# Causal differential attention followed by a gated feed-forward block

A Trainium2 kernel in raw Bass, and a series of changes to it. Each change is traced through the code, then its result is given.

`attention_steps` builds one list of steps, and each compute engine walks that list in its own queue; `with_lags` moves some kinds of step slightly later on Scalar and Vector. Tensor projects queries, keys and values, computes scores into the four banks of `S`, transposes the mixed probabilities and accumulates PV. Scalar computes the exponentials, while Vector and Pool form low-order halves so that products of split operands keep precision; Pool also computes the factors and most of the mixes. Work banks `T`, `R` and `O` are reused through `free_bank`, and small buffers such as `v_sum` rotate over slots. Counting semaphores such as `t_lo`, `r_free`, `kv_dve` and `v_lo` order the engines, with the awaited count taken from tables that number the steps.

## The inputs

The reference program's inputs, by name, type and shape:

~~~text
L0_attn_hidden_states: float32 [1, 2048, 256]
L0_attn_Wqkv_w: float32 [4096, 256]
L0_attn_Wqkv_b: float32 [4096]
L0_attn_lambda_q1: float32 [128]
L0_attn_lambda_k1: float32 [128]
L0_attn_lambda_q2: float32 [128]
L0_attn_lambda_k2: float32 [128]
L0_attn_subln_w: float32 [256]
L0_attn_out_w: float32 [256, 2048]
L0_attn_out_b: float32 [256]
L0_ffn_SU_ug: float32 [256]
L0_ffn_SU_dp: float32 [1024]
L0_ffn_Wscale_ug: float32 [2048]
L0_ffn_Wscale_dp: float32 [256]
L0_ffn_W_up: float32 [1024, 256]
L0_ffn_W_gate: float32 [1024, 256]
L0_ffn_W_down: float32 [256, 1024]
~~~

## The kernel

This version passes the check below. Parts that the changes do not touch are left out, as marked.

~~~python
import math
from contextlib import ExitStack
import concourse.bass as bass
from concourse import mybir
F32 = mybir.dt.float32
F32R = mybir.dt.float32r
ALU = mybir.AluOpType
ACT = mybir.ActivationFunctionType
X = mybir.AxisListType.X
P = 128
SEQ = 2048
HID = 256
D = 128
NQH = 16
NKH = 8
GROUPS = NKH // 2
INTER = 1024
JT = INTER // 128
TILES = SEQ // P
CT = HID // P
LAMBDA_INIT = 0.8 - 0.6 * math.exp(-0.3 * 1)
SCALE = float(D) ** -0.5
EPS = 1e-5
BANK = 512
QB = BANK // P
DUOS = TILES
ALL_DUOS = GROUPS * DUOS
CHUNKS = 5
NS = 4
E1_SLOTS = 2 * CHUNKS
E2_SLOTS = CHUNKS
PT_SLOTS = 3
MASKED = -1e30
LOWEST = -3e38
K_CHUNKS = SEQ // BANK
V_UNITS = TILES // 2
K_COL = NQH
SUBLN_COL = K_COL + NKH
WS_COL = SUBLN_COL + CT
SU_COL = WS_COL + 2 * JT
SUD_COL = SU_COL + CT
COLS = SUD_COL + JT
PAIR_ORDER = (3, 7, 4, 2, 5, 1, 6, 0)
LAST_ORDER = (0, 7, 1, 6, 2, 5, 3, 4)
HALVES = ('TSSTSSTPTSoQTPPPTO', 'TSTSSOSTPSoQTPPTP')
HEAD = {0: 'QVK', 1: 'SVSVSQVSVS', 2: 'SVSKSVSQVS', 3: 'TSTSSOSTPSoQTPPTP'}
TURN_OF_GROUP = {0: 'TSSTKSSTPKTSoKQTPPKPTO', 2: 'TSSTSSTPTSoQTPPPTOVV', 3: 'VTVSVTVSSOVSTVPSoQTPPTP',
                 27: 'TSTSSOSTPSoQTPPTPw', 28: 'TSSTSSTPTSoQTPPPTOk', 31: 'TSKTSSKOSTPKSoQTPKPTP'}
LAST_GROUP = {5: 'TSTSSOSTPSoQTPPTPH', 12: 'TSSTSSTPbTSoQTPPbPTO',
              13: 'TSTSSNOSTPSoNQTPPTP', 14: 'TSSTSSTPNTSoQTPPNPTO', 15: 'TSTSSNOSTPSfoNQTPPTP',
              16: 'TSSTSSTPNTSfoQTPPNPTO', 17: 'TSTSSNOSTPSfoQNTPPTP', 18: 'TSSTSSTPNTSfoQTPPNPTO',
              19: 'TSTSSbOSTPSoQTPbPTP', 20: 'TSSTSSTPTSfoQTPPPTO', 21: 'TSTSSNOSTPSfoNQTPPTP',
              22: 'TSSTSSTPNTSfoQTPPNPTO', 23: 'TSTSSNOSTPSfoNQTPPTP', 24: 'TSSTSSTPNbTSoQTPPNbPTO',
              25: 'TSTSSNOSTPSoQNTPPTP', 26: 'TSSTSSTPNTSfoQTPPNPTO', 27: 'TSTSSOSTPSfoQTPPTP',
              28: 'TSSTSSfTPbTSfoQTPPbPTO', 30: 'TSSTSSfTPTSfoQTPPPTO', 31: 'TSTSSfOSTPSfoQTPPTP'}
LAST_HALVES = ('UToTUPTUToOUP', 'UTUTOTUPUPTPO', 'UToTUTTUOoPUo')
DVE_MIXES = (3,)
EXPS_AT = {'PV': 2, 'OT': 0, 'QP': 0, 'T': 0, 'S': 2, 'OP': 2, 'N': 0, 'NA': 0, 'Z': 0, 'HAD': 0, 'FB': 0, 'FH': 0, 'F': 0}
FACTOR_LAG = 0
MIXES_A_STEP = 1
SCALAR_LAGS = {'K': 1, 'V': 1, 'QP': 0, 'OP': 0}
VECTOR_LAGS = {'PV': 1, 'T': 1, 'OT': 1, 'Z': 1, 'F': 1, 'WO': 1, 'K': 1, 'V': 1, 'X': 1, 'FH': 1, 'U': 1}
FFN_CHUNKS = SEQ // BANK
Z_COLS = (0, 3 * BANK, BANK, 2 * BANK)
def chunk_tiles(c):
    return (2 * c, 2 * c + 1, TILES - 2 - 2 * c, TILES - 1 - 2 * c)
def pair_of(u):
    return (LAST_ORDER if u // (DUOS // 2) == GROUPS - 1 else PAIR_ORDER)[u % (DUOS // 2)]
def chunk_blocks(i):
    n = i + 1
    k = -(-n // QB)
    return [n // k + (c < n % k) for c in range(k)]
def first_key(i, c):
    return P * sum(chunk_blocks(i)[:c])
def duo_chunks(d):
    out = []
    e = 2 * pair_of(d // 2) + d % 2
    for n, (i, s) in enumerate(sorted(((TILES - 1 - e, 0), (e, 1)))):
        blocks = chunk_blocks(i)
        for c, b in enumerate(blocks):
            out.append((2 * d + n, s, i, c, b * P, c + 1 == len(blocks)))
    assert len(out) == CHUNKS
    return out
def attention_steps():
    steps, exps_due, factors_due, mixes_due = [], [], [], []
    to_turn, to_project = [], []
    def emit(kind, what):
        n = len(steps)
        exps = [exps_due.pop(0)[0] for _ in range(EXPS_AT.get(kind, 1))
                if exps_due and exps_due[0][1] < n]
        factors = [f for f, at in factors_due if at <= n]
        factors_due[:] = [x for x in factors_due if x[1] > n]
        mixes = [mixes_due.pop(0) for _ in range(MIXES_A_STEP) if mixes_due]
        assert kind != "T" or what not in mixes + mixes_due
        steps.append((kind, what, exps, factors, mixes))
        for d, m, j in exps:
            if m == 1 and duo_chunks(d)[j][5]:
                factors_due.append((duo_chunks(d)[j][0], n + FACTOR_LAG))
        for o in factors:
            mixes_due.extend((o // 2, j) for j, ch in enumerate(duo_chunks(o // 2)) if ch[0] == o)
        if kind == "S":
            d, m, j = what
            o, last = duo_chunks(d)[j][0], duo_chunks(d)[j][5]
            if last:
                exps_due.extend(((d, m, jj), n) for jj, ch in enumerate(duo_chunks(d)) if ch[0] == o)
        if kind == "PV" and duo_chunks(what[0])[what[1]][5]:
            to_turn.append(duo_chunks(what[0])[what[1]][0])
        if kind == "OT":
            to_project.append(what)
        if kind == "OP" and what % (2 * DUOS) >= 2 * DUOS - 2 and what // (2 * DUOS) + 1 < GROUPS:
            emit("WO", (what // (2 * DUOS) + 1, next(ch[1] for ch in duo_chunks(what // 2) if ch[0] == what)))
    def pv_part(h):
        db = (h - 3) // 2 if h % 2 else (h - 4) // 2
        if not 0 <= db < ALL_DUOS:
            return []
        widths = [c[4] for c in duo_chunks(db)]
        cut = min(range(1, CHUNKS), key=lambda n: abs(sum(widths[:n]) - sum(widths[n:])))
        return [(db, j) for j in (range(cut) if h % 2 else range(cut, CHUNKS))]
    for kind, what in (("LN", 0), ("LN", 1), ("NX", 0), ("WK", 0), ("LN", 2), ("NX", 1), ("X", 0), ("X", 1), ("WQ", 0),
                       ("X", 2), ("X", 3), ("NX", 2), ("LN", 3), ("K", (0, 0, 0)), ("K", (0, 0, 1)), ("QP", (0, 1, 0)),
                       ("X", 4), ("X", 5), ("NX", 3), ("S", (0, 0, 0)), ("S", (0, 0, 1)), ("K", (0, 0, 2)),
                       ("QP", (0, 0, 0)), ("K", (0, 1, 0)), ("X", 6), ("X", 7), ("S", (0, 0, 2)), ("K", (0, 1, 1)),
                       ("QP", (0, 1, 1)), ("S", (0, 0, 3)), ("LAM", None), ("K", (0, 1, 2)), ("S", (0, 0, 4)),
                       ("QP", (0, 0, 1))):
        emit(kind, what)
    def norm_steps(c, parts):
        return [("NA", (c, half)) if part == "add" else ("N", (c, part, half)) for part in parts for half in range(2)]
    def turn_steps(c):
        return [("Z", (c, ct)) for ct in range(CT)]
    def fold_steps(n):
        return [("FH", n), ("FH", n + 1), ("F", n), ("F", n + 1)]
    keys, values = [], []
    norms = [x for c in range(2) for x in norm_steps(c, (0, 1, "add", 2, 3)) + turn_steps(c)]
# ... lines 134 to 145 left out
    def emit_gated():
        k, up = divmod(gated[0], 2)
        gated[0] += 1
        emit("U" if up else "G", k)
        if not up and k > 0:
            emit("HH", k - 1)
        if up:
            for what in with_gated.get(k, ()):
                emit(*what)
    for h in range(2 * ALL_DUOS + 3):
        d, m = divmod(h, 2)
        group, at = divmod(h, 2 * DUOS)
        scores = [("S", (d, m, j)) for j in range(CHUNKS)] if 0 < h < 2 * ALL_DUOS else []
        part = pv_part(h)
        turns, products = [("T", x) for x in part], [("PV", x) for x in part]
        extra = [("QP", (h // 4 + 1, h % 4 // 2, h % 2))] if h // 4 + 1 < ALL_DUOS // 2 else []
        if group == 0 and at == 0:
            keys.extend(("K", (0, km, K_CHUNKS - 1)) for km in range(2))
        if group < GROUPS and at == (0 if group == 0 else 2):
            values.extend(("V", (group, v)) for v in range(V_UNITS))
        if 0 < group < GROUPS and at == 0:
            keys.extend(("K", (group, 1, c)) for c in range(K_CHUNKS))
        if group + 1 < GROUPS and at == 2 * DUOS - 1:
            keys.extend(("K", (group + 1, 0, c)) for c in range(K_CHUNKS))
        split_q = [("WQ", group + 1)] if group + 1 < GROUPS else []
        split_k = [("WK", group + 1)] if group + 1 < GROUPS else []
        if d >= ALL_DUOS:
            pattern = LAST_HALVES[h - 2 * ALL_DUOS]
# ... lines 174 to 186 left out
                if to_project:
                    emit("OP", to_project.pop(0))
            elif what == "U":
                emit_gated()
            else:
                queue = {"T": turns, "S": scores, "P": products, "Q": extra, "K": keys, "V": values,
                         "w": split_q, "k": split_k, "N": norms, "f": folds, "H": hadamard, "b": added_up}[what]
                if queue:
                    emit(*queue.pop(0))
        if h == 3:
            for s in range(2):
                emit("WO", (0, s))
        for what in (*turns, *scores, *products, *keys, *extra):
            emit(*what)
        del keys[:]
        if at == 3:
            assert not values
    assert not (exps_due or factors_due or mixes_due or norms or folds or added_up)
    while to_turn or to_project:
        if to_turn:
            emit("OT", to_turn.pop(0))
        emit_gated()
        if to_project:
            emit("OP", to_project.pop(0))
    for c in range(FFN_CHUNKS):
        while gated[0] < 2 * JT * (c + 1):
            emit_gated()
# ... lines 214 to 225 left out
def with_lags(steps, lags):
    placed = []
    for n, (kind, what, exps, factors, mixes) in enumerate(steps):
        lag = lags.get(kind, 0)
        placed.append((n - 0.5, ("DUE", None, exps, [], [])))
        placed.append((n + lag + (0.25 if lag else 0), (kind, what, [], [], [])))
        placed.append((n + 0.5, ("DUE", None, [], factors, mixes)))
    return [step for _, step in sorted(placed, key=lambda p: p[0])]
def placer(nc, first, end=229344):
    at = [first]
    def place(name, shape, dt=F32):
        size = 4
        for n in shape[1:]:
            size *= n
        made = nc.alloc_sbuf_tensor_at(name, shape, dt, offset=at[0])
        at[0] += -(-size // 32) * 32
        assert at[0] <= end, (name, at[0])
        return made
    place.at = lambda: at[0]
    return place
def build(nc, hidden, w_qkv, w_o, cols, rows, lams, w_ug, w_d, out):
# ... lines 247 to 249 left out
    with ExitStack() as whole:
        def semaphores(stack, *names):
            return [stack.enter_context(nc.semaphore(n)) for n in names]
        whole.enter_context(nc.allow_non_contiguous_dma(reason="short columns of biases and scales"))
        S = [whole.enter_context(nc.psum_tensor(f"score_bank{b}", [P, BANK], F32)) for b in range(NS)]
        T = [whole.enter_context(nc.psum_tensor(f"turn_bank{b}", [P, BANK], F32)) for b in range(2)]
        O = whole.enter_context(nc.psum_tensor("sum_bank", [P, BANK], F32))
        R = whole.enter_context(nc.psum_tensor("proj_bank", [P, BANK], F32))
# ... lines 258 to 266 left out
        with ExitStack() as att:
# ... lines 268 to 317 left out
            def raw_w(f):
                return w_raw[:, f % 2, :].rearrange("p (ct n) -> p ct n", ct=CT)
# ... lines 320 to 322 left out
            def wug(f, co):
                return ((k_hi[:, co, 3 * BANK:], k_lo[:, co, 3 * BANK:]),
                        (v_hl[:, 12 + co, :], v_hl[:, 14 + co, :]),
                        (wq_hi[:, co, :], wq_lo[:, co, :]),
                        (v_hl[:, 10 + co, :], w3_lo[:, co, :]))[f]
# ... lines 328 to 346 left out
            def in_halves(jt, c):
                return jt >= 6 or (c % 2 == 1 and jt < 2)
            def h_source(c, jt, ap):
                return ap.rearrange("p (a n) -> p a n", a=2) if in_halves(jt, c) else ap
            def h_tile(c, jt, lo, tt):
                ap = h_of(c, jt)[lo]
                if in_halves(jt, c):
                    return ap[:, tt // 2, tt % 2 * P:(tt % 2 + 1) * P]
                return ap[:, tt * P:(tt + 1) * P]
# ... lines 356 to 422 left out
            WORK = (T[0], T[1], R, O)
# ... lines 424 to 441 left out
            def bank_for(*use):
                return WORK[bank_of[use]]
            def wait_mixed(eng, q):
                if q % CHUNKS in DVE_MIXES:
                    eng.wait_ge(p_dve, dve_mixed[q])
                else:
                    eng.wait_ge(p_pool, pool_mixed[q])
            def tile_of(o):
                return next(ch[1:3] for ch in duo_chunks(o // 2) if ch[0] == o)
            def s_use(d, m, j):
                return CHUNKS * (2 * d + m) + j
# ... lines 453 to 456 left out
            def last_value(tile):
                return max(CHUNKS * d + j for d in last_duos for j, ch in enumerate(duo_chunks(d))
                           if first_key(ch[2], ch[3]) + ch[4] > tile * P)
# ... lines 460 to 463 left out
            def q_cols(i):
                return (i % 2) * P
            def first_q_token(u, s):
                first = 2 * pair_of(u)
                return (TILES - 2 - first) * P if s == 0 else first * P
            block = att.enter_context(nc.Block())
            @block.sync
            def _(sp):
                sp.dma_start(x_in[:, 0:2, :], x_tiles[:, 0:2, :]).then_inc(x_landed[0], 16)
                sp.dma_start(x_in[:, 4:6, :], x_tiles[:, 4:6, :]).then_inc(x_landed[1], 16)
                sp.dma_start(w_raw[:, :, BANK:2 * BANK], w_qkv[0][:, :, BANK:2 * BANK]).then_inc(first_w_landed, 16)
                sp.dma_start(x_in[:, 8:12, :], x_tiles[:, 8:12, :]).then_inc(x_landed[2], 16)
                sp.dma_start(col[:, :], cols[:, :]).then_inc(cols_landed, 16)
                sp.dma_start(lam_in[:, :, :], lams.rearrange("(a k) d -> a k d", a=1).broadcast_to([P, 4, D]))\
                  .then_inc(lam_landed, 16)
                sp.dma_start(bv[:, :, :], rows[0:GROUPS, :].rearrange("(a g) d -> a g d", a=1)
                             .broadcast_to([P, GROUPS, HID])).then_inc(rows_landed, 16)
                sp.dma_start(out_b_row[:, :], rows[GROUPS:GROUPS + 1, :].broadcast_to([P, HID]))\
                  .then_inc(rows_landed, 16)
                for g in range(GROUPS):
                    if g > 0:
                        sp.wait_ge(w_lo, max(w_use["WO", (g - 1, s)] for s in range(2)) + 1)
                        sp.dma_start(w_raw[:, :, :], w_qkv[g]).then_inc(w_landed, 16)
                    sp.wait_ge(w_lo, max(w_use["WQ", g], w_use["WK", g]) + 1)
                    sp.dma_start(w_raw[:, 0, :], w_o[g]).then_inc(w_landed, 16)
                sp.wait_ge(r_free, r_use["OP", last_first_visit] + 1)
                sp.dma_start(wsd_row[:, :], rows[GROUPS + 1:GROUPS + 2, :].broadcast_to([P, HID]))\
                  .then_inc(wsd_landed, 16)
                def load_input(c):
                    a, b = chunk_tiles(c)[0], chunk_tiles(c)[2]
                    sp.dma_start(z[:, 0:2, :], x_tiles[:, a:a + 2, :]).then_inc(xr_landed, 16)
                    sp.dma_start(z[:, 2:4, :], x_tiles[:, b:b + 2, :]).then_inc(xr_landed, 16)
                sp.wait_ge(w_lo, max(w_use["WO", (GROUPS - 1, s)] for s in range(2)) + 1)
                for f in range(2):
                    sp.dma_start(raw_w(f), w_ug[f]).then_inc(raw_landed[f], 16)
                sp.wait_ge(kv_dve, last_value_split + 1)
                load_input(0)
                sp.wait_ge(t_full, t_use["Z", (0, 1)] + 1)
                load_input(1)
                sp.wait_ge(folded_ready, 2)
                sp.dma_start(raw_w(2), w_ug[2]).then_inc(raw_landed[2], 16)
                sp.wait_ge(folded_ready, 4)
                sp.dma_start(raw_w(3), w_ug[3]).then_inc(raw_landed[3], 16)
                sp.wait_ge(t_full, t_use["Z", (1, 1)] + 1)
                load_input(2)
                sp.wait_ge(t_full, last_turn[CHUNKS * (ALL_DUOS - 1) - 1] + 1)
                sp.dma_start(wd_a, w_d.rearrange("p (q n) -> p q n", q=4)).then_inc(wd_landed, 16)
                sp.wait_ge(t_full, t_use["Z", (2, 1)] + 1)
                load_input(3)
                for n in range(TILES):
                    sp.wait_ge(d_final, n + 1)
                    sp.dma_start(out_tiles[:, chunk_tiles(n // QB)[n % QB], :], d_out[:, n % 4, 0:HID])\
                      .then_inc(stored[n % 4], 16)
                for k in range(4):
                    sp.wait_ge(stored[k], 16 * (TILES // 4))
                sp.wait_ge(w_landed, 16 * 2 * GROUPS)
                sp.wait_ge(rows_landed, 32)
            @block.tensor
            def _(pe):
                def free_bank(*use):
                    last = before[use]
                    if last and last[0] in ("T", "OT", "Z", "F", "X"):
                        pe.wait_ge(t_lo, t_use[last] + 1)
                    elif last and last[0] in ("QP", "OP"):
                        pe.wait_ge(r_free, r_use[last] + 1)
                    elif last and last[0] in ("K", "V"):
                        pe.wait_ge(kv_dve, kv_use[last] + 1)
                    elif last and last[0] == "DN":
                        pe.wait_ge(d_sum_ready, last[1] + 1)
                    elif last:
                        pe.wait_ge(o_ready, last[1] + 1)
                    return bank_for(*use)
                def score_bank(k):
                    if k >= NS:
                        pe.wait_ge(s_act, k - NS + 1)
                        pe.wait_ge(s_dve, k - NS + 1)
                    return S[k % NS]
                pe.wait_ge(ident_ready, 1)
                for kind, what, *_ in steps:
                    if kind == "X":
                        q, ct = divmod(what, CT)
                        pe.wait_ge(xn_act, 2 * q + 2)
                        pe.wait_ge(xn_dve, 2 * q + 2)
                        bank = free_bank(kind, what)
                        for t in range(4):
                            mm = pe.transpose(bank[:, t * P:(t + 1) * P],
                                              x_in[:, 4 * q + t, ct * P:(ct + 1) * P], ident[:, :])
                        mm.then_inc(t_full, 1)
                    elif kind == "S":
                        d, m, j = what
                        _, s, i, c, w, _ = duo_chunks(d)[j]
                        key = first_key(i, c)
                        if d % 2 == 0:
                            pe.wait_ge(r_free, r_use["QP", (d // 2, s, m)] + 1)
                        if d % DUOS == 0:
                            pe.wait_ge(kv_dve, kv_use["K", (d // DUOS, m, (key + w - 1) // BANK)] + 1)
                        bank = score_bank(s_use(d, m, j))
                        at = q_cols(i)
# ... lines 562 to 566 left out
                        pe.matmul(bank[:, 0:w], qh, kl, start=False, stop=False)
                        pe.matmul(bank[:, 0:w], ql, kh, start=False, stop=True).then_inc(s_full, 1)
                    elif kind == "T":
                        d, j = what
# ... lines 571 to 573 left out
                        for b in range(w // P):
                            mm = pe.transpose(bank[:, b * P:(b + 1) * P],
                                              e1[:, q % E1_SLOTS, b * P:(b + 1) * P], ident[:, :])
                        mm.then_inc(t_full, 1)
                    elif kind == "PV":
                        d, j = what
                        o, _, i, c, w, _ = duo_chunks(d)[j]
                        q, first = CHUNKS * d + j, first_key(i, c) // P
                        if d % DUOS == 0:
                            pe.wait_ge(v_lo, n_v[d // DUOS, (first + w // P - 1) // 2] + 1)
                        bank = free_bank(kind, o) if c == 0 else bank_for(kind, o)
                        pe.wait_ge(t_lo, t_use["T", what] + 1)
                        for b in range(w // P):
                            kt = first + b
                            pe.matmul(bank[:, :], pT_hi[:, q % PT_SLOTS, b * P:(b + 1) * P], v_hl[:, kt, :],
                                      start=(kt == 0), stop=False)
                            mm = pe.matmul(bank[:, 0:HID], pT_lo[:, q % PT_SLOTS, b * P:(b + 1) * P],
                                           v_hl[:, kt, 0:HID], start=False, stop=(kt == i))
                        mm.then_inc(pv_done, 1)
                    elif kind == "K":
                        g, m, c = what
                        pe.wait_ge(w_lo, w_use["WK", g] + 1)
                        if g == 0:
                            pe.wait_ge(t_lo, t_use["X", CT * c + 1] + 1)
                        bank, n = free_bank(kind, what), 0
                        for ct in range(CT):
                            for w, x in ((wkv_hi, xT_hi), (wkv_hi, xT_lo), (wkv_lo, xT_hi)):
                                mm = pe.matmul(bank[:, :], w[:, ct, m * D:(m + 1) * D],
                                               x[:, ct, c * BANK:(c + 1) * BANK], start=(n == 0), stop=(n == 5))
                                n += 1
                        mm.then_inc(kv_full, 1)
                    elif kind == "V":
                        g, v = what
                        if g == 0:
                            pe.wait_ge(t_lo, t_use["X", CT * (v // 2) + 1] + 1)
                        bank = free_bank(kind, what)
                        for tt in range(2):
                            tok, n = (2 * v + tt) * P, 0
                            for ct in range(CT):
                                for x, w in ((xT_hi, wkv_hi), (xT_hi, wkv_lo), (xT_lo, wkv_hi)):
                                    mm = pe.matmul(bank[:, tt * HID:(tt + 1) * HID], x[:, ct, tok:tok + P],
                                                   w[:, ct, HID:2 * HID], start=(n == 0), stop=(n == 5))
                                    n += 1
                        mm.then_inc(kv_full, 1)
                    elif kind == "OT":
                        pe.wait_ge(o_ready, what + 1)
                        bank = free_bank(kind, what)
                        for et in range(CT):
                            mm = pe.transpose(bank[:, et * P:(et + 1) * P],
                                              o_sum[:, what % 2, et * P:(et + 1) * P], ident[:, :])
                        mm.then_inc(t_full, 1)
                    elif kind == "OP":
                        o, s = what, tile_of(what)[0]
                        if o % (2 * DUOS) < 2:
                            pe.wait_ge(w_lo, w_use["WO", (o // (2 * DUOS), s)] + 1)
                        bank = free_bank(kind, what)
                        pe.wait_ge(t_lo, t_use["OT", o] + 1)
                        n = 0
                        for et in range(CT):
                            for a, w in ((oT_hi, wo_hi), (oT_hi, wo_lo), (oT_lo, wo_hi)):
                                mm = pe.matmul(bank[:, 0:HID], a[:, o % 2, et * P:(et + 1) * P],
                                               w[:, s, et, :], start=(n == 0), stop=(n == 5))
                                n += 1
                        mm.then_inc(r_full, 1)
                    elif kind == "QP":
                        u, s, m = what
                        if u % (DUOS // 2) == 0:
                            pe.wait_ge(w_lo, w_use["WQ", 2 * u // DUOS] + 1)
                        head, tok = (2 * s + m) * D, first_q_token(u, s)
                        if u == 0:
                            pe.wait_ge(t_lo, t_use["X", CT * ((tok + HID - 1) // BANK) + 1] + 1)
                        bank, n = free_bank(kind, what), 0
                        for ct in range(CT):
                            for w, x in ((wq_hi, xT_hi), (wq_hi, xT_lo), (wq_lo, xT_hi)):
                                mm = pe.matmul(bank[:, 0:HID], w[:, ct, head:head + D],
                                               x[:, ct, tok:tok + HID], start=(n == 0), stop=(n == 5))
                                n += 1
                        mm.then_inc(r_full, 1)
                    elif kind == "F":
                        if what == 0:
# ... lines 654 to 659 left out
                    elif kind == "Z":
                        c, ct = what
                        pe.wait_ge(z_ready, QB * c + QB)
                        bank = free_bank(kind, what)
                        for t in range(QB):
                            mm = pe.transpose(bank[:, t * P:(t + 1) * P], z[:, t, ct * P:(ct + 1) * P], ident[:, :])
                        mm.then_inc(t_full, 1)
                    elif kind in ("G", "U"):
                        c, jt = divmod(what, JT)
                        up = kind == "U"
                        b = 2 * (what % 2) + up
                        if what < 2:
                            pe.wait_ge(s_act, last_score - (last_score - b) % NS + 1)
                        else:
                            pe.wait_ge(h_ready if up else g_act, what - 1)
                        if jt == 0 and not up:
                            pe.wait_ge(t_lo, t_use["Z", (c, 1)] + 1)
                        if c == 0 and jt % 2 == 0 and not up:
                            pe.wait_ge(t_lo, t_use["F", jt + 1] + 1)
                        at, n = 2 * (jt % 2) * P + up * P, 0
                        for ct in range(CT):
                            w_hi_part, w_lo_part = wug(jt // 2, ct)
                            for w, x in ((w_hi_part, xT_hi), (w_hi_part, xT_lo), (w_lo_part, xT_hi)):
                                mm = pe.matmul(S[b][:, :], w[:, at:at + P], x[:, ct, Z_COLS[c]:Z_COLS[c] + BANK],
                                               start=(n == 0), stop=(n == 5))
                                n += 1
                        mm.then_inc(u_full if up else g_full, 1)
                    elif kind == "DN":
                        c, tt = divmod(what, QB)
                        if tt == 0:
                            pe.wait_ge(h_lo_ready, JT * c + JT)
                        if what == 0:
                            pe.wait_ge(t_lo, t_use["F", 11] + 1)
                        bank = free_bank(kind, what)
                        for jt in range(JT):
                            pe.matmul(bank[:, :], h_tile(c, jt, 0, tt), wd_hl[:, jt, :], start=(jt == 0), stop=False)
                            mm = pe.matmul(bank[:, 0:HID], h_tile(c, jt, 1, tt), wd_hl[:, jt, 0:HID], start=False,
                                           stop=(jt == JT - 1))
                        mm.then_inc(d_full, 1)
            @block.scalar
            def _(act):
                def exponentials(exps):
                    for d, m, j in exps:
                        o, s, _, c, w, _ = duo_chunks(d)[j]
                        q, k = CHUNKS * d + j, s_use(d, m, j)
                        act.wait_ge(neg_ready, 4 * d + 2 * m + o % 2 + 1)
                        if m == 0 and q >= E1_SLOTS:
                            act.wait_ge(t_full, t_use["T", divmod(q - E1_SLOTS, CHUNKS)] + 1)
                        if m == 1 and q >= E2_SLOTS:
                            wait_mixed(act, q - E2_SLOTS)
                        e = e1[:, q % E1_SLOTS, 0:w] if m == 0 else e2[:, q % E2_SLOTS, 0:w]
                        act.activation(e, S[k % NS][:, 0:w], ACT.Exp, bias=negmx[:, d % 2, m, s:s + 1],
                                       accum_out=ssum[:, d % 4, s, m, c:c + 1]).then_inc(s_act, 1)
# ... lines 713 to 716 left out
                for kind, what, exps, _, _ in with_lags(steps, SCALAR_LAGS):
# ... lines 718 to 726 left out
                    elif kind == "PV":
                        d, j = what
                        o, _, _, _, _, last = duo_chunks(d)[j]
                        if last:
                            act.wait_ge(pv_done, CHUNKS * d + j + 1)
                            if o >= 2:
                                act.wait_ge(msq_ready, o - 1)
# ... lines 734 to 889 left out
            def _(dve):
# ... lines 891 to 903 left out
                for kind, what, _, factors, mixes in with_lags(steps, VECTOR_LAGS):
# ... lines 905 to 930 left out
                    elif kind == "PV":
                        d, j = what
                        o, _, _, _, _, last = duo_chunks(d)[j]
                        if last:
                            dve.wait_ge(o_half_ready, o + 1)
                            if o >= 2:
                                dve.wait_ge(t_full, t_use["OT", o - 2] + 1)
                                dve.wait_ge(msq_ready, o - 1)
                            dve.tensor_tensor(o_sum[:, o % 2, :], bank_for(kind, o)[:, 0:HID],
                                              o_half[:, o % 2, :], ALU.add).then_inc(o_ready, 1)
                    elif kind == "OT":
                        o, u = what, t_use[kind, what]
                        dve.wait_ge(t_hi, u + 1)
                        dve.tensor_tensor(oT_lo[:, o % 2, :], bank_for(kind, o)[:, 0:HID],
                                          oT_hi[:, o % 2, :].bitcast(F32), ALU.subtract).then_inc(t_lo, 1)
                    elif kind == "QP":
                        u, s, m = what
                        dve.wait_ge(r_hi, n_qp[what] + 1)
                        head = u // (DUOS // 2) * 4 + 2 * s + m
                        dve.scalar_tensor_tensor(out=q_lo[:, u % 2, s, m, :], in0=bank_for(kind, what)[:, 0:HID],
                                                 scalar=bq[:, head:head + 1],
                                                 in1=q_hi[:, u % 2, s, m, :].bitcast(F32),
                                                 op0=ALU.add, op1=ALU.subtract).then_inc(r_free, 1)
                    elif kind == "K":
                        g, m, c = what
                        dve.wait_ge(kv_act, kv_use[kind, what] + 1)
                        at, keys = K_COL + 2 * g + m, slice(c * BANK, (c + 1) * BANK)
                        dve.scalar_tensor_tensor(out=k_lo[:, m, keys], in0=bank_for(kind, what)[:, :],
                                                 scalar=col[:, at:at + 1], in1=k_hi[:, m, keys].bitcast(F32),
                                                 op0=ALU.add, op1=ALU.subtract).then_inc(kv_dve, 1)
                    elif kind == "V":
                        g, v = what
                        dve.wait_ge(kv_full, kv_use[kind, what] + 1)
                        if n_v[what] == 0:
                            dve.wait_ge(rows_landed, 32)
                        if n_v[what] >= 2:
                            dve.wait_ge(v_lo, n_v[what] - 1)
                        for tt in range(2):
                            ins = dve.tensor_tensor(v_sum[:, n_v[what] % 2, tt * HID:(tt + 1) * HID],
                                                    bank_for(kind, what)[:, tt * HID:(tt + 1) * HID],
                                                    bv[:, g, :], ALU.add)
                        ins.then_inc(kv_dve, 1)
                    elif kind == "OP":
                        o, u = what, r_use[kind, what]
                        _, i = tile_of(o)
                        dve.wait_ge(r_full, u + 1)
                        dve.wait_ge(rms_ready, o + 1)
                        dve.wait_ge(r_free, u)
                        so_far = out_b_row[:, :] if first_visit[o] else acc[:, i, :]
                        dve.scalar_tensor_tensor(out=acc[:, i, :], in0=bank_for(kind, o)[:, 0:HID],
                                                 scalar=rms[:, o % 4:o % 4 + 1], in1=so_far,
                                                 op0=ALU.mult, op1=ALU.add).then_inc(r_free, 1)
# ... lines 983 to 989 left out
                    elif kind == "X":
                        q, ct = divmod(what, CT)
                        dve.wait_ge(t_hi, t_use[kind, what] + 1)
                        dve.tensor_tensor(xT_lo[:, ct, q * BANK:(q + 1) * BANK], bank_for(kind, what)[:, :],
                                          xT_hi[:, ct, q * BANK:(q + 1) * BANK].bitcast(F32), ALU.subtract)\
                           .then_inc(t_lo, 1)
                    elif kind == "NX":
                        dve.wait_ge(rstd_ready, what + 1)
                        for t in range(4 * what + 2, 4 * what + 4):
                            dve.tensor_scalar(x_in[:, t, :], x_in[:, t, :], mv[:, t, 0:1], rstd[:, t:t + 1],
                                              ALU.subtract, ALU.mult).then_inc(xn_dve, 1)
                    elif kind == "WQ":
                        dve.wait_ge(w_hi, w_use[kind, what] + 1)
                        dve.scalar_tensor_tensor(out=wq_lo[:, :, :], in0=w_raw[:, :, 0:BANK], scalar=SCALE,
                                                 in1=wq_hi[:, :, :].bitcast(F32), op0=ALU.mult,
                                                 op1=ALU.subtract).then_inc(w_lo, 1)
                        if what == 0:
                            dve.wait_ge(cols_landed, 16)
                            dve.tensor_scalar(bq[:, :], col[:, 0:NQH], SCALE, None, ALU.mult).then_inc(b_ready, 1)
                            dve.tensor_scalar(subln_s[:, :], col[:, SUBLN_COL:SUBLN_COL + CT], 1.0 - LAMBDA_INIT,
                                              None, ALU.mult).then_inc(b_ready, 1)
                    elif kind == "WK":
                        dve.wait_ge(w_hi, w_use[kind, what] + 1)
                        dve.tensor_tensor(wkv_lo[:, :, :], w_raw[:, :, BANK:2 * BANK],
                                          wkv_hi[:, :, :].bitcast(F32), ALU.subtract).then_inc(w_lo, 1)
# ... lines 1015 to 1131 left out
            def _(pool):
                def factor(o):
                    d, s = o // 2, tile_of(o)[0]
                    pool.wait_ge(sums_ready, o + 1)
                    pool.tensor_tensor(inv_s2[:, d % 4, s:s + 1], s12[:, d % 4, s, 1:2], neg_one[:, :],
                                       ALU.pow).then_inc(ratio_step, 1)
                    pool.wait_ge(ratio_step, o + 1)
                    if o == 0:
                        pool.wait_ge(lam_ready, 1)
                    pool.tensor_scalar(ratio[:, d % 4, s:s + 1], s12[:, d % 4, s, 0:1],
                                       inv_s2[:, d % 4, s:s + 1], neg_lam[:, 0:1], ALU.mult, ALU.mult)\
                        .then_inc(ratio_ready, 1)
                def mix(d, j):
                    o, s, _, _, w, _ = duo_chunks(d)[j]
                    q = CHUNKS * d + j
                    a, b = e1[:, q % E1_SLOTS, 0:w], e2[:, q % E2_SLOTS, 0:w]
                    pool.wait_ge(ratio_ready, o + 1)
                    pool.tensor_scalar(b, b, ratio[:, d % 4, s:s + 1], 0.0, ALU.mult, ALU.add)\
                        .then_inc(e2_scaled, 1)
                    pool.wait_ge(e2_scaled, pool_mixed[q])
                    pool.tensor_tensor(a, a, b, ALU.add).then_inc(p_pool, 1)
                def norm(o):
                    d, s, c = o // 2, tile_of(o)[0], slice(o % 4, o % 4 + 1)
                    s1 = s12[:, d % 4, s, 0:1]
                    pool.wait_ge(msq_ready, o + 1)
                    pool.tensor_tensor(rms_a[:, c], s1, s1, ALU.mult).then_inc(rms_step, 1)
                    pool.wait_ge(rms_step, 2 * o + 1)
                    pool.tensor_scalar(rms_b[:, c], rms_a[:, c], EPS, msq[:, c], ALU.mult, ALU.add)\
                        .then_inc(rms_step, 1)
                    pool.wait_ge(rms_step, 2 * o + 2)
                    if o >= 4:
                        pool.wait_ge(r_free, r_use["OP", o - 4] + 1)
                    pool.tensor_tensor(rms[:, c], rms_b[:, c], half_neg[:, 0:1], ALU.pow)\
                        .then_inc(rms_ready, 1)
                pool.memset(ident[:, :], 0.0).then_inc(ident_base, 1)
                pool.memset(mask[:, :], 0.0).then_inc(ident_base, 1)
                pool.memset(half_neg[:, :], -0.5).then_inc(ident_base, 1)
# ... lines 1169 to 1171 left out
                                   base=0, pattern=[[-1, P]], channel_multiplier=1).then_inc(ident_ready, 1)
                pool.affine_select(out=mask[:, BANK - P:], in_=mask[:, BANK - P:], compare_op=ALU.is_ge,
                                   fill=MASKED, base=0, pattern=[[-1, P]], channel_multiplier=1)\
                    .then_inc(mask_ready, 1)
                for kind, what, _, factors, mixes in steps:
                    for o in factors:
                        factor(o)
                    if kind == "OT":
                        norm(what)
                    elif kind == "V":
                        g, v = what
                        pool.wait_ge(kv_act, kv_use[kind, what] + 1)
                        pool.tensor_tensor(v_hl[:, 2 * v:2 * v + 2, HID:2 * HID],
                                           v_sum[:, n_v[what] % 2, :].rearrange("p (t n) -> p t n", t=2),
                                           v_hl[:, 2 * v:2 * v + 2, 0:HID].bitcast(F32), ALU.subtract)\
                            .then_inc(v_lo, 1)
                    elif kind == "HAD":
                        pool.wait_ge(cols_landed, 16)
                        pool.tensor_scalar(su_s[:, :], col[:, SU_COL:SU_COL + CT], float(HID) ** -0.5, 0.0,
                                           ALU.mult, ALU.add).then_inc(scales_ready, 1)
                        pool.tensor_scalar(sud_s[:, :], col[:, SUD_COL:SUD_COL + JT], float(INTER) ** -0.5, 0.0,
                                           ALU.mult, ALU.add).then_inc(scales_ready, 1)
                        pool.wait_ge(kv_act, kv_use["V", (GROUPS - 1, V_UNITS - 1)] + 1)
                        pool.wait_ge(v_lo, GROUPS * V_UNITS)
                        grown = ident[:, :]
                        for stage in range(7):
# ... lines 1198 to 1209 left out
                    elif kind == "FB":
# ... lines 1211 to 1216 left out
                        pool.tensor_tensor(folded[:, co, :], raw_w(f)[:, 0, :], raw_w(f)[:, 1, :],
                                           ALU.subtract if co else ALU.add).then_inc(folded_ready, 1)
                    elif kind == "N" and what[1] % 2 == 0 and what[2] == 1:
                        c, part, _ = what
# ... lines 1221 to 1286 left out
_INS = ['hidden', 'w_qkv', 'w_o', 'cols', 'rows', 'lams', 'w_ug', 'w_d']
# ... lines 1288 to 1309 left out
def kernel(**inputs):
# ... lines 1311 to 1317 left out
    for name in _INS:
        a = _np.ascontiguousarray(laid[name])
        arrays[f"in_{name}_dram"] = a
        args.append(nc.dram_tensor(f"in_{name}_dram", a.shape, _mybir.dt.from_np(a.dtype), kind="ExternalInput").ap())
    out = nc.dram_tensor("out_0_dram", (1, SEQ, HID), _mybir.dt.float32, kind="ExternalOutput").ap()
# ... lines 1323 to 1326 left out
~~~

## The check

Each version is built for the chip and then run in the instruction-level simulator with its race detector on. The run must end, and the outputs must be finite and agree with the reference within bounds. A version can fail by a data race (a PSUM bank conflict among them), a semaphore race, a deadlock, NaN or inf, wrong values, a read of memory that it has not written, or a refusal by the build. The simulator fills memory that was never written with NaN and refuses most reads of bytes that still belong to an earlier tile.

## Change 1, to the kernel above

This one passes the check and is taken as given; a later change starts from it.

~~~diff
--- before.py
+++ after.py
@@ -83,6 +83,7 @@
     return out
 def attention_steps():
     steps, exps_due, factors_due, mixes_due = [], [], [], []
+    values_due = []
     to_turn, to_project = [], []
     def emit(kind, what):
         n = len(steps)
@@ -970,6 +971,13 @@
                                                     bank_for(kind, what)[:, tt * HID:(tt + 1) * HID],
                                                     bv[:, g, :], ALU.add)
                         ins.then_inc(kv_dve, 1)
+                    elif kind == "VL":
+                        g, v = what
+                        dve.wait_ge(kv_act, kv_use["V", what] + 1)
+                        dve.tensor_tensor(v_hl[:, 2 * v:2 * v + 2, HID:2 * HID],
+                                          v_sum[:, n_v[what] % 2, :].rearrange("p (t n) -> p t n", t=2),
+                                          v_hl[:, 2 * v:2 * v + 2, 0:HID].bitcast(F32), ALU.subtract)\
+                           .then_inc(v_lo, 1)
                     elif kind == "OP":
                         o, u = what, r_use[kind, what]
                         _, i = tile_of(o)
~~~

## Change 2, on top of change 1

~~~diff
--- before.py
+++ after.py
@@ -43,7 +43,7 @@
 PAIR_ORDER = (3, 7, 4, 2, 5, 1, 6, 0)
 LAST_ORDER = (0, 7, 1, 6, 2, 5, 3, 4)
 HALVES = ('TSSTSSTPTSoQTPPPTO', 'TSTSSOSTPSoQTPPTP')
-HEAD = {0: 'QVK', 1: 'SVSVSQVSVS', 2: 'SVSKSVSQVS', 3: 'TSTSSOSTPSoQTPPTP'}
+HEAD = {0: 'QVKV', 1: 'SVSVSVSQVS', 2: 'SVSSVSQS', 3: 'TSTSSOSTPSoQTPPTP'}
 TURN_OF_GROUP = {0: 'TSSTKSSTPKTSoKQTPPKPTO', 2: 'TSSTSSTPTSoQTPPPTOVV', 3: 'VTVSVTVSSOVSTVPSoQTPPTP',
                  27: 'TSTSSOSTPSoQTPPTPw', 28: 'TSSTSSTPTSoQTPPPTOk', 31: 'TSKTSSKOSTPKSoQTPKPTP'}
 LAST_GROUP = {5: 'TSTSSOSTPSoQTPPTPH', 12: 'TSSTSSTPbTSoQTPPbPTO',
@@ -59,7 +59,7 @@
 FACTOR_LAG = 0
 MIXES_A_STEP = 1
 SCALAR_LAGS = {'K': 1, 'V': 1, 'QP': 0, 'OP': 0}
-VECTOR_LAGS = {'PV': 1, 'T': 1, 'OT': 1, 'Z': 1, 'F': 1, 'WO': 1, 'K': 1, 'V': 1, 'X': 1, 'FH': 1, 'U': 1}
+VECTOR_LAGS = {'WK': 1, 'PV': 1, 'T': 1, 'OT': 1, 'Z': 1, 'F': 1, 'WO': 1, 'K': 1, 'V': 1, 'X': 1, 'FH': 1, 'U': 1}
 FFN_CHUNKS = SEQ // BANK
 Z_COLS = (0, 3 * BANK, BANK, 2 * BANK)
 def chunk_tiles(c):
@@ -104,6 +104,10 @@
             o, last = duo_chunks(d)[j][0], duo_chunks(d)[j][5]
             if last:
                 exps_due.extend(((d, m, jj), n) for jj, ch in enumerate(duo_chunks(d)) if ch[0] == o)
+        if kind == "V" and what[0] == 0:
+            values_due.append((what, n + 2))
+        elif values_due and values_due[0][1] <= n and kind != "VL":
+            emit("VL", values_due.pop(0)[0])
         if kind == "PV" and duo_chunks(what[0])[what[1]][5]:
             to_turn.append(duo_chunks(what[0])[what[1]][0])
         if kind == "OT":
@@ -117,12 +121,12 @@
         widths = [c[4] for c in duo_chunks(db)]
         cut = min(range(1, CHUNKS), key=lambda n: abs(sum(widths[:n]) - sum(widths[n:])))
         return [(db, j) for j in (range(cut) if h % 2 else range(cut, CHUNKS))]
-    for kind, what in (("LN", 0), ("LN", 1), ("NX", 0), ("WK", 0), ("LN", 2), ("NX", 1), ("X", 0), ("X", 1), ("WQ", 0),
-                       ("X", 2), ("X", 3), ("NX", 2), ("LN", 3), ("K", (0, 0, 0)), ("K", (0, 0, 1)), ("QP", (0, 1, 0)),
-                       ("X", 4), ("X", 5), ("NX", 3), ("S", (0, 0, 0)), ("S", (0, 0, 1)), ("K", (0, 0, 2)),
-                       ("QP", (0, 0, 0)), ("K", (0, 1, 0)), ("X", 6), ("X", 7), ("S", (0, 0, 2)), ("K", (0, 1, 1)),
-                       ("QP", (0, 1, 1)), ("S", (0, 0, 3)), ("LAM", None), ("K", (0, 1, 2)), ("S", (0, 0, 4)),
-                       ("QP", (0, 0, 1))):
+    for kind, what in (("LN", 0), ("LN", 1), ("NX", 0), ("WK", 0), ("NX", 1), ("X", 0), ("X", 1), ("X", 2), ("X", 3),
+                       ("LN", 2), ("WQ", 0), ("K", (0, 0, 0)), ("NX", 2), ("K", (0, 1, 0)), ("LN", 3), ("K", (0, 0, 1)),
+                       ("QP", (0, 1, 0)), ("X", 4), ("X", 5), ("NX", 3), ("K", (0, 1, 1)), ("S", (0, 0, 0)),
+                       ("QP", (0, 1, 1)), ("S", (0, 0, 1)), ("K", (0, 0, 2)), ("X", 6), ("X", 7), ("QP", (0, 0, 0)),
+                       ("S", (0, 0, 2)), ("K", (0, 1, 2)), ("S", (0, 0, 3)), ("LAM", None), ("K", (0, 0, 3)),
+                       ("QP", (0, 0, 1)), ("S", (0, 0, 4))):
         emit(kind, what)
     def norm_steps(c, parts):
         return [("NA", (c, half)) if part == "add" else ("N", (c, part, half)) for part in parts for half in range(2)]
@@ -161,7 +165,7 @@
         turns, products = [("T", x) for x in part], [("PV", x) for x in part]
         extra = [("QP", (h // 4 + 1, h % 4 // 2, h % 2))] if h // 4 + 1 < ALL_DUOS // 2 else []
         if group == 0 and at == 0:
-            keys.extend(("K", (0, km, K_CHUNKS - 1)) for km in range(2))
+            keys.append(("K", (0, 1, K_CHUNKS - 1)))
         if group < GROUPS and at == (0 if group == 0 else 2):
             values.extend(("V", (group, v)) for v in range(V_UNITS))
         if 0 < group < GROUPS and at == 0:
@@ -202,7 +206,7 @@
         del keys[:]
         if at == 3:
             assert not values
-    assert not (exps_due or factors_due or mixes_due or norms or folds or added_up)
+    assert not (values_due or exps_due or factors_due or mixes_due or norms or folds or added_up)
     while to_turn or to_project:
         if to_turn:
             emit("OT", to_turn.pop(0))
@@ -1186,7 +1190,7 @@
                         factor(o)
                     if kind == "OT":
                         norm(what)
-                    elif kind == "V":
+                    elif kind == "V" and what[0] > 0:
                         g, v = what
                         pool.wait_ge(kv_act, kv_use[kind, what] + 1)
                         pool.tensor_tensor(v_hl[:, 2 * v:2 * v + 2, HID:2 * HID],
~~~

The change moves the low split of group 0's values from Pool to "VL" steps on the Vector engine, reorders the opening steps and lags WK by one. Two things are to be checked: whether each "VL" precedes, in the Vector engine's order, the V whose v_lo wait counts it, and whether the kv_act wait in "VL" covers the writes of v_sum and v_hl it reads.

Each V of group 0 is queued by `values_due.append((what, n + 2))`, and a later step of another kind emits one VL. Through `HEAD[0]` to `HEAD[2]` the list runs V0, V1, VL0, V2, VL1, V3, VL2, V4, VL3, VL4, V5, VL5, V6, VL6, V7, VL7, with other steps between. The lag moves each V by 1.25 places and leaves that order. From V2 on, V number v waits for `v_lo` v - 1, which VL0 to VL(v - 2) supply, all ahead of it on Vector: V2 needs VL0, V7 needs VL0 to VL5. Pool skips group 0 by `what[0] > 0`, so nothing else fills the count.

`kv_use` numbers K and V together, and `SCALAR_LAGS` gives both 1, so count `kv_use["V", what] + 1` includes this V. Pool's branch reads the same `v_sum` and `v_hl`, and `kv_act` is its only wait although Vector writes `v_sum`; the count therefore stands behind both writes. Each VL lies at least three places behind its V, so Vector has issued its `v_sum` writes before it waits, and no circle forms.

Verdict: it passes the check.

Result: the version passed the check.

## Change 3, on top of change 2

~~~diff
--- before.py
+++ after.py
@@ -59,7 +59,7 @@
 FACTOR_LAG = 0
 MIXES_A_STEP = 1
 SCALAR_LAGS = {'K': 1, 'V': 1, 'QP': 0, 'OP': 0}
-VECTOR_LAGS = {'WK': 1, 'PV': 1, 'T': 1, 'OT': 1, 'Z': 1, 'F': 1, 'WO': 1, 'K': 1, 'V': 1, 'X': 1, 'FH': 1, 'U': 1}
+VECTOR_LAGS = {'PV': 1, 'T': 1, 'OT': 1, 'Z': 1, 'F': 1, 'WO': 1, 'K': 1, 'V': 1, 'X': 1, 'FH': 1, 'U': 1}
 FFN_CHUNKS = SEQ // BANK
 Z_COLS = (0, 3 * BANK, BANK, 2 * BANK)
 def chunk_tiles(c):
~~~

The change removes the WK entry from VECTOR_LAGS, so the Vector engine writes wkv_lo at the WK step's own place in its order. Two things are to be checked: whether the w_hi count awaited there can be reached without a later Vector step, and whether the increments of w_lo still come in the order that w_use numbers them.

WK 0 is step 3 of the list, behind LN 0, LN 1 and NX 0, and Vector waits there with `dve.wait_ge(w_hi, w_use[kind, what] + 1)`. WK is in neither lag table now, so the rounding into `wkv_hi` also belongs to step 3. Its weights come from the third DMA of `sp`, which has no wait in front. Vector's steps 0 to 2 carry no lag and lie ahead, so no later Vector step is needed. For groups 1 to 3, WK is the closing `k` of `'TSSTSSTPTSoQTPPPTOk'`. A lag moves a step by 1.25 places, so only the step directly in front can still be pending on Vector, and the kernel above runs the same pattern with no lag on WK and passes the check.

`w_lo` rises at WK, WQ and WO. The list has WK 0, WQ 0 and the two WO of group 0. Each later group has WQ in half 27, WK in half 28, and WO only after the previous group's last OPs, in the following halves. WQ and WK stand at their own places, and WO's lag of 1.25 cannot carry it across halves. The increments keep list order.

Verdict: it passes the check.

Result: the version passed the check.

## Change 4, to the kernel above

~~~diff
--- before.py
+++ after.py
@@ -605,7 +605,7 @@
                     elif kind == "V":
                         g, v = what
                         if g == 0:
-                            pe.wait_ge(t_lo, t_use["X", CT * (v // 2) + 1] + 1)
+                            pe.wait_ge(s_dve, CT * (v // 2) + CT)
                         bank = free_bank(kind, what)
                         for tt in range(2):
                             tok, n = (2 * v + tt) * P, 0
@@ -641,7 +641,7 @@
                             pe.wait_ge(w_lo, w_use["WQ", 2 * u // DUOS] + 1)
                         head, tok = (2 * s + m) * D, first_q_token(u, s)
                         if u == 0:
-                            pe.wait_ge(t_lo, t_use["X", CT * ((tok + HID - 1) // BANK) + 1] + 1)
+                            pe.wait_ge(s_dve, CT * ((tok + HID - 1) // BANK) + CT)
                         bank, n = free_bank(kind, what), 0
                         for ct in range(CT):
                             for w, x in ((wq_hi, xT_hi), (wq_hi, xT_lo), (wq_lo, xT_hi)):
@@ -692,9 +692,11 @@
                             pe.wait_ge(t_lo, t_use["F", 11] + 1)
                         bank = free_bank(kind, what)
                         for jt in range(JT):
-                            pe.matmul(bank[:, :], h_tile(c, jt, 0, tt), wd_hl[:, jt, :], start=(jt == 0), stop=False)
-                            mm = pe.matmul(bank[:, 0:HID], h_tile(c, jt, 1, tt), wd_hl[:, jt, 0:HID], start=False,
-                                           stop=(jt == JT - 1))
+                            h_hi, h_lo = h_tile(c, jt, 0, tt), h_tile(c, jt, 1, tt)
+                            w_hi, w_low = wd_hl[:, jt, 0:HID], wd_hl[:, jt, HID:2 * HID]
+                            pe.matmul(bank[:, 0:HID], h_hi, w_hi, start=(jt == 0), stop=False)
+                            pe.matmul(bank[:, 0:HID], h_hi, w_low, start=False, stop=False)
+                            mm = pe.matmul(bank[:, 0:HID], h_lo, w_hi, start=False, stop=(jt == JT - 1))
                         mm.then_inc(d_full, 1)
             @block.scalar
             def _(act):
~~~

The change makes the first V and QP steps wait on s_dve in place of t_lo, and splits each wide DN matmul into two that accumulate in columns 0:HID. Two things are to be checked: whether s_dve can reach the awaited counts there, and only after xT_hi and xT_lo are written, and whether the readers of a DN bank take their sum from columns 0:HID alone.

`score_bank` waits for `s_dve` at `k - NS + 1`, so this semaphore counts score banks that Vector has finished with; X steps raise `t_lo` instead. The first QP is `("QP", (0, 1, 0))`. `pair_of(0)` is 3, so `first_q_token` gives 6 * 128 = 768, (768 + 255) // 512 is 1, and the new line asks for `s_dve` 4. In the list the first S comes four steps after this QP, so no score has been computed and `s_dve` is 0.

Tensor holds back the QP matmuls, and `r_full` stays 0. Scalar has no projection to round into `q_hi`, so `r_hi` stays 0. Vector takes QP without lag and stands at `dve.wait_ge(r_hi, n_qp[what] + 1)`, in front of every S step, so it finishes with no score bank and `s_dve` stays 0. Tensor waits for Vector, Vector for Scalar and Scalar for Tensor.

The three DN matmuls now write columns 0:HID alone. DN waits for `h_lo_ready`, behind G and U steps whose first waits are on the last scores, so Tensor stops before that code and its readers matter.

Verdict: it deadlocks.

Result: the version deadlocked.

~~~text
DeadlockException: Deadlock detected!
simulate(): machine quiescent with 16 timeline(s) still parked — deadlock:
  Core 0: DVE waits for ACT, ACT waits for PE, PE waits for DVE.
  Core 0: DVE is stuck at I-16940 (TensorScalarPtr, kernel.py:952): r_hi (Sem132) is 0 and m
~~~
